# A change to a kernel

A Trainium2 kernel in Tile for eight cores. Each change is traced through the code before it is run; then its result is given, and at the end why.

## The inputs

From the reference program:

~~~python
kernel_name = 'mk_xattn_ffn_d1_seqx_r4_bb3585'
~~~

The reference program's inputs, by name, type and shape, before any split over the cores:

~~~text
x: bfloat16 [8, 256, 512]
ctx_2048: bfloat16 [8, 256, 512]
L0_xattn_ssm_kernel: bfloat16 [32, 512]
L0_xattn_D: bfloat16 [32]
L0_ffn_gate_w: bfloat16 [16, 512]
L0_ffn_w_gate: bfloat16 [16, 512, 352]
L0_ffn_w_up: bfloat16 [16, 512, 352]
L0_ffn_w_down: bfloat16 [16, 352, 512]
L0_ffn_sw_gate: bfloat16 [512, 704]
L0_ffn_sw_up: bfloat16 [512, 704]
L0_ffn_sw_down: bfloat16 [704, 512]
~~~

## The kernel

This version passes the check below. Lines that stand in the diff are not repeated here, as marked.

~~~python
import concourse.bass as bass
from concourse import mybir
from concourse.libnrt import PhysicalAddress, get_dma_mask_from_physical, logical_to_physical_core_id
from concourse.masks import make_identity
BF = mybir.dt.bfloat16
F32 = mybir.dt.float32
I32 = mybir.dt.int32
OP = mybir.AluOpType
AF = mybir.ActivationFunctionType
AX = mybir.AxisListType
G = [list(range(8))]
def input_shard_spec():
    c = ("core_a", "core_b", "hbm")
    return {
        "x": (None, c, None),
        "ctx_2048": (None, c, None),
        "L0_xattn_ssm_kernel": (c, None),
        "L0_xattn_D": (c,),
        "L0_ffn_w_gate": (c, None, None),
        "L0_ffn_w_up": (c, None, None),
        "L0_ffn_w_down": (c, None, None),
    }
def _view(ap, off, dims):
    return bass.AP(ap.tensor, ap.offset + off, [list(ap.ap[0])] + [list(d) for d in dims])
# ... lines 25 to 59 stand in the diff
        wg = sb.tile([128, 2, 4, 352], BF, name="wg")
        wu = sb.tile([128, 2, 4, 352], BF, name="wu")
        wd = sb.tile([128, 2, 3, 512], BF, name="wd")
        with tc.issue_after(wload.ins):
            nc.sync.dma_start(out=swg[:], in_=ins["L0_ffn_sw_gate"][:, :].rearrange("(c p) i -> p c i", p=128))
            nc.sync.dma_start(out=swu[:], in_=ins["L0_ffn_sw_up"][:, :].rearrange("(c p) i -> p c i", p=128))
            nc.sync.dma_start(out=swd[:, 0:5, :], in_=ins["L0_ffn_sw_down"][0:640, :].rearrange("(c p) h -> p c h", p=128))
            nc.sync.dma_start(out=swd[0:64, 5, :], in_=ins["L0_ffn_sw_down"][640:704, :])
            for e in (1, 0):
                nc.sync.dma_start(out=wg[:, e], in_=ins["L0_ffn_w_gate"][e].rearrange("(c p) i -> p c i", p=128))
# ... lines 70 to 179 stand in the diff
                y = bank([128, 320])
                for mb in range(lb + 1):
                    T.matmul(y[:], W[:, h, (lb - mb) * 128:(lb - mb + 1) * 128],
                             kv[:, mb].rearrange("p (b h) d i -> p b h (d i)", h=4)[:, :, h],
                             start=(mb == 0), stop=(mb == lb))
                S.copy(ysb[:, :, h, :], y[:].rearrange("p (b f) -> p b f", b=8))
            yv = ysb[:].rearrange("p b h (d i) -> p (b h) d i", d=5)
            z1 = sb.tile([128, 32, 5, 8], BF, name="z1", bufs=2)
            z2 = sb.tile([128, 32, 3, 8], BF, name="z2", bufs=2)
            V.tensor_tensor(z1[:], yv, bcast(q0, lb, 5), op=OP.mult)
            V.tensor_tensor(z2[:, :, 0:3:2, :], yv[:, :, 1:4:2, :], window(q1, lb, 0, 2), op=OP.mult)
            V.tensor_tensor(z2[:, :, 1, :], yv[:, :, 2, :], _view(q0[:, lb], 2, [[12, 32], [1, 8]]), op=OP.mult)
            ot = bank([128, 32, 8])
            for k in range(2):
                T.matmul(ot[:, 16 * k:16 * k + 16, :], x[:, k, lb * 128:(lb + 1) * 128], ident[:], start=(k == 0), stop=False, skip_group_check=True)
            for d in range(5):
                T.matmul(ot[:, :, d:8], ident[:], z1[:, :, d, 0:8 - d], start=False, stop=False, skip_group_check=True)
                if d:
                    T.matmul(ot[:, :, 0:d], ident[:], z1[:, :, d, 8 - d:8], start=False, stop=False, skip_group_check=True)
# ... lines 199 to 241 stand in the diff
        V.tensor_tensor(perm(em), perm(ex), snd[:], op=OP.mult)
        zs = sb.tile([128, 2, 1], F32, name="zs")
        s4 = sb.tile([128, 2, 1], F32, name="s4")
        V.tensor_reduce(zs[:, :, 0], ex[:], axis=AX.X, op=OP.add)
        V.tensor_reduce(s4[:, :, 0], em[:], axis=AX.X, op=OP.add)
# ... lines 247 to 333 stand in the diff
        for j in range(2):
            T.matmul(wep[:, j], E[0:16, j], wt[:], start=True, stop=True)
        wsel = sb.tile([128, 4, 16], F32, name="wsel")
# ... lines 337 to 345 stand in the diff
        V.tensor_scalar(tz[:], wt[:, 0], 0.0, 16384.0, op0=OP.is_equal, op1=OP.mult)
        rw = sb.tile([16, 16, 16], BF, name="rw")
        V.tensor_tensor(rw[:], _view(tz[:], 0, [[0, 16], [1, 16]]), _view(hmask[0:16], 0, [[1, 16], [0, 16]]), op=OP.mult)
        rp = bank([128, 256])
        T.matmul(rp[:], ones[0:32, :], rsel[:], start=True, stop=False)
        T.matmul(rp[:], ones[0:16, :], rw[:], start=False, stop=True)
# ... lines 352 to 372 stand in the diff
                glu(mid, blk, 128 if blk < 2 else 96, wg[:, e], wu[:, e], lambda c: xgT[:, c, e], blk * 128)
            for hf in range(2):
                d = bank([128, 512])
                for blk in range(3):
                    n = 128 if blk < 2 else 96
                    T.matmul(d[:], mid[0:n, blk, hf * 128:(hf + 1) * 128], wd[0:n, e, blk], start=(blk == 0), stop=(blk == 2))
                wc = wcol[:, hf, e:e + 1]
                if e == 1:
                    S.activation(eo[:, e, hf], d[:], AF.Copy, scale=wc)
                else:
                    m = bank([128, 512])
                    for sbk in range(2):
                        T.matmul(m[:], dup[:, sbk, hf * 128:(hf + 1) * 128], eo[:, 1, sbk], start=(sbk == 0), stop=(sbk == 1))
                    ms = sb.tile([128, 512], F32, name="ms", bufs=2)
                    S.copy(ms[:], m[:])
                    V.scalar_tensor_tensor(eo[:, e, hf], d[:], wc, ms[:], op0=OP.mult, op1=OP.add)
                sc = P.indirect_dma_start(out=ypart[:, :], out_offset=bass.IndirectOffsetOnAxis(ap=sidi[:, hf, e:e + 1], axis=0),
                                          in_=eo[:, e, hf], in_offset=None, bounds_check=2047, oob_is_err=False)
# ... lines 391 to 420 stand in the diff
~~~

## The check

Each version is built for the chip and then run in the instruction-level simulator with its race detector on. The run must end, and the outputs must be finite and agree with the reference within bounds. A version can fail by a data race, a semaphore race, a deadlock, NaN or inf, wrong values, a read of memory that it has not written, or a refusal by the build. The simulator fills memory that was never written with NaN and refuses most reads of bytes that still belong to an earlier tile. Tile gives a tile its slot at its first write; tiles of one tag take their slots in the order in which the code first writes them, while other ready work may be reordered; a deadlock over slots is found when the kernel is built.

## Change 1, to the kernel above

~~~diff
--- before.py
+++ after.py
@@ -25,35 +25,48 @@
 def kernel(tc, ins, outs):
     nc = tc.nc
     out = outs[0]
-    x_d, c_d = ins["x"], ins["ctx_2048"]
-    agbuf = nc.dram_tensor("agbuf", [2048, 512], BF)
+    x_d, c_d, ker = ins["x"], ins["ctx_2048"], ins["L0_xattn_ssm_kernel"]
+    ROW = 516
+    agbuf = nc.dram_tensor("agbuf", [2048, ROW], BF)
     ypart = nc.dram_tensor("ypart", [2048, 512], BF)
-    kp = nc.dram_tensor("kp", [4, 640], BF)
+    kp = nc.dram_tensor("kp", [4, 256], BF)
     V, S, P, T = nc.vector, nc.scalar, nc.gpsimd, nc.tensor
     with tc.sbuf_pool(name="sb", bufs=1) as sb, tc.psum_pool(name="ps", bufs=1) as pp:
         def bank(shape, dt=F32):
             return pp.tile(shape, dt, name="bank", tag="bank", bufs=6)
         ctx = sb.tile([128, 2, 512], BF, name="ctx")
         x = sb.tile([128, 2, 512], BF, name="x")
-        kpad = sb.tile([4, 640], BF, name="kpad")
-        kin = sb.tile([4, 512], BF, name="kin")
-        dcol = sb.tile([4, 1], BF, name="dcol")
+        kz = sb.tile([4, 128], BF, name="kz")
+        db = sb.tile([128, 4], BF, name="db")
+        W = sb.tile([128, 4, 512], BF, name="W")
+        gw = sb.tile([16, 512], BF, name="gw")
+        wz = sb.tile([128, 512], BF, name="wz")
         flat = lambda d: d[:, :, :].rearrange("b c l -> (b c) l").rearrange("(k p) l -> p k l", p=128)
-        nc.sync.dma_start(out=kin[:], in_=ins["L0_xattn_ssm_kernel"][:, :])
-        nc.scalar.dma_start(out=dcol[:], in_=ins["L0_xattn_D"][:].unsqueeze(1))
+        kpa, kera = kp[:, :], ker[:, :]
+        V.memset(kz[:], 0.0)
+        V.memset(wz[:], 0.0)
+        nc.sync.dma_start(out=kp[:, 128:256], in_=ker[:, 0:128])
+        nc.scalar.dma_start(out=kp[:, 0:128], in_=kz[:])
         nc.sync.dma_start(out=ctx[:], in_=flat(c_d))
         nc.scalar.dma_start(out=x[:], in_=flat(x_d))
-        gw = sb.tile([16, 512], BF, name="gw")
+        nc.sync.dma_start(out=W[:, :, 0:128], in_=bass.AP(kpa.tensor, 1, [[1, 128], [256, 4], [1, 128]]))
+        dda = ins["L0_xattn_D"][:]
+        nc.scalar.dma_start(out=db[:], in_=bass.AP(dda.tensor, dda.offset, [[0, 128], [1, 4]]))
+        wload = nc.sync.dma_start(out=W[:, :, 128:512], in_=bass.AP(kera.tensor, kera.offset + 1, [[1, 128], [512, 4], [1, 384]]))
         nc.scalar.dma_start(out=gw[:], in_=ins["L0_ffn_gate_w"][:, :])
-        V.memset(kpad[:], 0.0)
-        V.tensor_copy(kpad[:, 128:640], kin[:])
-        V.tensor_add(kpad[:, 128:129], kin[:, 0:1], dcol[:])
-        nc.sync.dma_start(out=kp[:, :], in_=kpad[:])
-        W = sb.tile([128, 4, 512], BF, name="W")
-        kpa = kp[:, :]
-        wload = nc.sync.dma_start(out=W[:], in_=bass.AP(kpa.tensor, 1, [[1, 128], [640, 4], [1, 512]]))
+        def warm(n, src, rhs):
+            t = bank([128, 512])
+            for _ in range(n):
+                T.matmul(t[:], src, rhs, start=True, stop=True, skip_group_check=True)
+        warm(9, wz[:, 0:128], wz[:])
         ident = sb.tile([128, 128], BF, name="ident")
         make_identity(nc, ident[:])
+        ones = sb.tile([128, 128], BF, name="ones")
+        P.memset(ones[:], 1.0)
+        anti = sb.tile([128, 128], BF, name="anti")
+        P.affine_select(out=anti[:], in_=ones[:], pattern=[[1, 128]], compare_op=OP.is_equal, fill=0.0, base=-127, channel_multiplier=1)
+        DJ = sb.tile([128, 4, 128], BF, name="DJ")
+        P.tensor_tensor(DJ[:], _view(anti[:], 0, [[0, 4], [1, 128]]), _view(db[:], 0, [[1, 4], [0, 128]]), op=OP.mult)
         swg = sb.tile([128, 4, 704], BF, name="swg")
         swu = sb.tile([128, 4, 704], BF, name="swu")
         swd = sb.tile([128, 6, 512], BF, name="swd")
@@ -70,110 +83,74 @@
                 nc.sync.dma_start(out=wu[:, e], in_=ins["L0_ffn_w_up"][e].rearrange("(c p) i -> p c i", p=128))
                 nc.sync.dma_start(out=wd[:, e, 0:2], in_=ins["L0_ffn_w_down"][e, 0:256, :].rearrange("(c p) h -> p c h", p=128))
                 nc.sync.dma_start(out=wd[0:96, e, 2], in_=ins["L0_ffn_w_down"][e, 256:352, :])
-        def iota(name, parts, pattern, base, cm, dt=F32):
-            n = 1
-            for _, c in pattern:
-                n *= c
-            t = sb.tile([parts, n], dt, name=name)
-            P.iota(t[:], pattern=pattern, base=base, channel_multiplier=cm, allow_small_or_imprecise_dtypes=True)
-            return t
-        iota16 = iota("iota16", 128, [[1, 16], [0, 32]], 0, 0, BF)
-        iota16x = iota("iota16x", 128, [[16, 16], [0, 32]], -4096, 0, BF)
-        tvh = iota("tvh", 128, [[256, 8], [128, 2], [0, 2]], 0, 0, BF)
-        pcol = iota("pcol", 128, [[0, 1]], 0, 1)
-        lov = iota("lov", 128, [[-1, 16]], 16, 1, I32)
-        ev0 = iota("ev0", 32, [[1, 8], [0, 16]], 0, -1)
-        hv = iota("hv", 32, [[1, 16]], 0, -1)
-        ones = sb.tile([128, 128], BF, name="ones")
-        Tlt = sb.tile([128, 128], BF, name="Tlt")
-        Bm = sb.tile([128, 128], BF, name="Bm")
-        AmB = sb.tile([128, 128], BF, name="AmB")
-        P.memset(ones[:], 1.0)
-        v4 = lambda t: t[:].rearrange("p (a b) -> p a b", a=4)
-        P.affine_select(out=v4(Tlt), in_=v4(ones), pattern=[[32, 4], [0, 32]], compare_op=OP.is_gt, fill=0.0, base=0, channel_multiplier=-1)
-        P.affine_select(out=v4(Bm), in_=v4(ones), pattern=[[-32, 4], [0, 32]], compare_op=OP.is_ge, fill=0.0, base=0, channel_multiplier=1)
-        P.affine_select(out=v4(Bm), in_=v4(Bm), pattern=[[32, 4], [0, 32]], compare_op=OP.is_ge, fill=0.0, base=31, channel_multiplier=-1)
-        P.affine_select(out=AmB[:], in_=Bm[:], pattern=[[-1, 128]], compare_op=OP.is_ge, fill=0.0, base=0, channel_multiplier=1)
-        P.tensor_scalar(AmB[:], AmB[:], -1.0, None, op0=OP.mult)
-        I4k = sb.tile([128, 128], BF, name="I4k")
-        V.tensor_scalar(I4k[:], ident[:], -4096.0, None, op0=OP.mult)
-        lomask = sb.tile([128, 16], F32, name="lomask")
-        V.tensor_scalar(lov[:], lov[:], 15, None, op0=OP.bitwise_and)
-        V.tensor_scalar(lomask[:], lov[:], 0.0, None, op0=OP.is_equal)
-        E = sb.tile([32, 2, 128], BF, name="E")
-        etmp = sb.tile([32, 128], BF, name="etmp")
-        for hf in range(2):
-            V.tensor_scalar(E[:, hf], ev0[:], float(-8 * hf), None, op0=OP.is_equal)
-            V.tensor_scalar(etmp[:], ev0[:], float(-8 * hf - 16), None, op0=OP.is_equal)
-            V.tensor_add(E[:, hf], E[:, hf], etmp[:])
-        hmask = sb.tile([32, 16], F32, name="hmask")
-        htmp = sb.tile([32, 16], F32, name="htmp")
-        V.tensor_scalar(hmask[:], hv[:], 0.0, None, op0=OP.is_equal)
-        V.tensor_scalar(htmp[:], hv[:], -16.0, None, op0=OP.is_equal)
-        V.tensor_add(hmask[:], hmask[:], htmp[:])
-        rgate = sb.tile([128, 4, 8], F32, name="rgate")
-        V.memset(rgate[:], 1.0)
-        V.memset(rgate[:, :, 0:1], 0.0)
-        zer = sb.tile([128, 2048], BF, name="zer")
-        P.memset(zer[:], 0.0)
-        every = sb.tile([128, 8, 2, 512], BF, name="every")
-        P.memset(every[:], 0.0)
-        gs = sb.tile([16, 1], F32, name="gs")
-        gc = sb.tile([16, 512], BF, name="gc")
-        V.tensor_reduce(gs[:], gw[:], axis=AX.X, op=OP.add)
-        V.tensor_scalar(gs[:], gs[:], 1.0 / 512, None, op0=OP.mult)
-        V.tensor_scalar(gc[:], gw[:], gs[:], None, op0=OP.subtract)
-        gwp = bank([128, 4, 16], BF)
-        for c in range(4):
-            T.transpose(gwp[:, c], gc[:, c * 128:(c + 1) * 128], ident[0:16, 0:16])
-        gwT = sb.tile([128, 4, 16], BF, name="gwT")
-        V.tensor_copy(gwT[:], gwp[:])
         mhalf = sb.tile([128, 2], F32, name="mhalf")
         V.memset(mhalf[:], -0.5)
-        def layernorm(dst, src, nm, stat_src=None):
-            st = sb.tile([128, 2, 6], F32, name=nm + "st")
-            mv = sb.tile([128, 2, 2], F32, name=nm + "mv")
-            rs = sb.tile([128, 2], F32, name=nm + "rs")
-            for k in range(2):
-                V.bn_stats(st[:, k], (stat_src or src)[:, k])
-                V.bn_aggr(mv[:, k], st[:, k])
-            V.tensor_scalar(rs[:], mv[:, :, 1], 1e-5, None, op0=OP.add)
-            P.tensor_tensor(rs[:], rs[:], mhalf[:], op=OP.pow)
-            for k in range(2):
-                V.tensor_scalar(dst[:, k], src[:, k], mv[:, k, 0:1], rs[:, k:k + 1], op0=OP.subtract, op1=OP.mult)
-            return rs
-        def transposed(src):
-            t = bank([128, 4, 256], BF)
-            for lb in range(4):
-                for k in range(2):
-                    T.transpose(t[:, lb, k * 128:(k + 1) * 128], src[:, k, lb * 128:(lb + 1) * 128], ident[:])
-            return t
         def extended(src, nm):
-            ps = transposed(src)
-            pv = ps[:].rearrange("p l (g i) -> p l g i", i=8)
             e0 = sb.tile([128, 4, 32, 12], BF, name=nm + "e0")
             e1 = sb.tile([128, 4, 32, 12], BF, name=nm + "e1")
-            S.copy(e0[:, :, :, 0:8], pv)
-            V.tensor_copy(e0[:, :, :, 8:12], pv[:, :, :, 0:4])
-            V.tensor_copy(e1[:, :, :, 0:7], pv[:, :, :, 1:8])
-            S.copy(e1[:, :, :, 7:10], pv[:, :, :, 0:3])
+            for hb in range(2):
+                t = bank([128, 2, 256], BF)
+                for lb in range(2):
+                    for k in range(2):
+                        T.transpose(t[:, lb, k * 128:(k + 1) * 128], src[:, k, (2 * hb + lb) * 128:(2 * hb + lb + 1) * 128], ident[:])
+                pv = t[:].rearrange("p l (g i) -> p l g i", i=8)
+                sl = slice(2 * hb, 2 * hb + 2)
+                S.copy(e0[:, sl, :, 0:8], pv)
+                V.tensor_copy(e1[:, sl, :, 0:7], pv[:, :, :, 1:8])
+                V.tensor_copy(e0[:, sl, :, 8:12], pv[:, :, :, 0:4])
+                S.copy(e1[:, sl, :, 7:10], pv[:, :, :, 0:3])
             return e0, e1
-        ctxr = sb.tile([128, 2, 512], BF, name="ctxr")
-        V.tensor_copy(ctxr[:].rearrange("p k (b l) -> p (k b) l", l=128), _view(ctx[:], 127, [[128, 8], [-1, 128]]))
-        k0, k1 = extended(ctxr, "k")
-        q = sb.tile([128, 2, 512], BF, name="q")
-        layernorm(q, x, "ln1")
-        q0, q1 = extended(q, "q")
         def window(t, blk, d0, nd):
             return _view(t[:, blk], d0, [[12, 32], [2, nd], [1, 8]])
         def bcast(t, blk, nd):
             return _view(t[:, blk], 0, [[12, 32], [0, nd], [1, 8]])
+        ctxr = sb.tile([128, 2, 512], BF, name="ctxr")
+        V.tensor_copy(ctxr[:].rearrange("p k (b l) -> p (k b) l", l=128), _view(ctx[:], 127, [[128, 8], [-1, 128]]))
+        k0, k1 = extended(ctxr, "k")
         kv = sb.tile([128, 4, 32, 5, 8], BF, name="kv")
-        for mb in range(4):
+        def products(mb):
             eng = P if mb == 3 else V
-            eng.tensor_tensor(kv[:, mb, :, 0:5:2, :], bcast(k0, mb, 3), window(k0, mb, 0, 3), op=OP.mult)
-            eng.tensor_tensor(kv[:, mb, :, 1:5:2, :], bcast(k0, mb, 2), window(k1, mb, 0, 2), op=OP.mult)
+            o = eng.tensor_tensor(kv[:, mb, :, 0:5:2, :], bcast(k0, mb, 3), window(k0, mb, 0, 3), op=OP.mult)
+            return eng.tensor_tensor(kv[:, mb, :, 1:5:2, :], bcast(k0, mb, 2), window(k1, mb, 0, 2), op=OP.mult)
+        products(0)
+        V.tensor_tensor(W[:, :, 0:128], W[:, :, 0:128], DJ[:], op=OP.add)
+        q = sb.tile([128, 2, 512], BF, name="q")
+        st = sb.tile([128, 2, 6], F32, name="ln1st")
+        mv = sb.tile([128, 2, 2], F32, name="ln1mv")
+        rs = sb.tile([128, 2], F32, name="ln1rs")
+        for k in range(2):
+            V.bn_stats(st[:, k], x[:, k])
+            V.bn_aggr(mv[:, k], st[:, k])
+        V.tensor_scalar(rs[:], mv[:, :, 1], 1e-5, None, op0=OP.add)
+        P.tensor_tensor(rs[:], rs[:], mhalf[:], op=OP.pow)
+        for k in range(2):
+            V.tensor_scalar(q[:, k], x[:, k], mv[:, k, 0:1], rs[:, k:k + 1], op0=OP.subtract, op1=OP.mult)
+        q0, q1 = extended(q, "q")
+        products(1)
+        products(2)
+        kv3 = products(3)
+        gs = sb.tile([16, 1], F32, name="gs")
+        gc = sb.tile([16, 512], BF, name="gc")
+        gwT = sb.tile([128, 4, 16], BF, name="gwT")
+        rcv = sb.tile([128, 8, 2, 2], BF, name="rcv")
+        rcw = sb.tile([128, 8, 2, 2], BF, name="rcw")
+        snd = sb.tile([128, 8, 2, 2], BF, name="snd")
+        snw = sb.tile([128, 8, 2, 2], BF, name="snw")
         x2T = sb.tile([128, 4, 256], BF, name="x2T")
+        x2 = sb.tile([128, 2, 512], BF, name="x2")
+        stat = sb.tile([128, 2, 4], BF, name="stat")
+        st2 = sb.tile([128, 2, 2, 6], F32, name="ln2st")
+        mv2 = sb.tile([128, 2, 2], F32, name="ln2mv")
+        rs2 = sb.tile([128, 2], F32, name="ln2rs")
+        fin = [pp.tile([128, 512], F32, name="fin%d" % k) for k in range(2)]
+        lgp = bank([128, 2, 16])
+        m8 = sb.tile([128, 2, 8], F32, name="m8")
+        perm = lambda t: t[:].rearrange("p k (s e) -> p s k e", e=2)
+        f2 = lambda t: t[:].rearrange("p r k e -> p r (k e)")
+        agv = agbuf[:, :].rearrange("(r k p) h -> p r k h", p=128, k=2)
+        cc1 = tc.collective(replica_groups=G, shared_outs=[rcv[:], agbuf[:, :], rcw[:]], sems=5)
+        cc = cc1.__enter__()
+        incs = [None] * 5
         for lb in range(4):
             ysb = sb.tile([128, 8, 4, 40], BF, name="ysb", bufs=2)
             for h in range(4):
@@ -199,43 +176,143 @@
             for d in range(3):
                 T.matmul(ot[:], ident[:], z2[:, :, d, :], start=False, stop=(d == 2), skip_group_check=True)
             S.copy(x2T[:, lb], ot[:].rearrange("p g j -> p (g j)"))
-        lgp = bank([128, 2, 16])
-        for k in range(2):
-            for c in range(4):
-                T.matmul(lgp[:, k], x2T[:, c, k * 128:(k + 1) * 128], gwT[:, c], start=(c == 0), stop=(c == 3))
-        lg = sb.tile([128, 2, 16], F32, name="lg")
-        V.tensor_copy(lg[:], lgp[:])
-        m8 = sb.tile([128, 2, 8], F32, name="m8")
-        for k in range(2):
-            V.max(m8[:, k], lg[:, k])
-        snd = sb.tile([128, 8, 2, 2], BF, name="snd")
-        snw = sb.tile([128, 8, 2, 2], BF, name="snw")
-        rcv = sb.tile([128, 8, 2, 2], BF, name="rcv")
-        rcw = sb.tile([128, 8, 2, 2], BF, name="rcw")
-        perm = lambda t: t[:].rearrange("p k (s e) -> p s k e", e=2)
-        f2 = lambda t: t[:].rearrange("p r k e -> p r (k e)")
-        V.tensor_tensor(snd[:], perm(lg), _view(m8[:], 3, [[0, 8], [8, 2], [0, 2]]), op=OP.is_ge)
-        x2p = bank([128, 2, 512], BF)
-        for lb in range(4):
+            if lb == 0:
+                V.tensor_reduce(gs[:], gw[:], axis=AX.X, op=OP.add)
+                V.tensor_scalar(gs[:], gs[:], 1.0 / 512, None, op0=OP.mult)
+                V.tensor_scalar(gc[:], gw[:], gs[:], None, op0=OP.subtract)
+                gwp = bank([128, 4, 16], BF)
+                for c in range(4):
+                    T.transpose(gwp[:, c], gc[:, c * 128:(c + 1) * 128], ident[0:16, 0:16])
+                V.tensor_copy(gwT[:], gwp[:])
             for k in range(2):
-                T.transpose(x2p[:, k, lb * 128:(lb + 1) * 128], x2T[:, lb, k * 128:(k + 1) * 128], ident[:])
-        x2 = sb.tile([128, 2, 512], BF, name="x2")
-        S.copy(x2[:], x2p[:])
-        xn = sb.tile([128, 2, 512], BF, name="xn")
-        rs2 = layernorm(xn, x2, "ln2", x2p)
-        cc1 = tc.collective(replica_groups=G, shared_outs=[rcv[:], agbuf[:, :], rcw[:]], sems=3)
-        cc = cc1.__enter__()
-        i0 = cc.remote_dma_broadcast_einops(f2(rcv), f2(snd), remote_sem=cc.sems[0], rearrange="R p S f -> S p R f")
-        i1 = cc.remote_dma_broadcast_einops(
-            agbuf[:, :].rearrange("(r k p) h -> p r k h", p=128, k=2), xn[:], remote_sem=cc.sems[1], repeat="R p k h -> S p R k h")
-        agtrig = cc.last_trigger
-        for qd in range(4):
-            z = nc.sync.dma_start(
-                out=ypart[512 * qd:512 * (qd + 1), :].rearrange("(p r) h -> p (r h)", p=128), in_=zer[:])
-            tc.add_manual_dep(z.ins, agtrig.ins.name, mybir.DependencyInfo(mybir.DependencyClass.Sync, mybir.DependencyReason.DATA),
-                              reason="the zeros give way to the token exchange")
+                T.matmul(lgp[:, k], x2T[:, lb, k * 128:(k + 1) * 128], gwT[:, lb], start=(lb == 0 and k == 0), stop=(lb == 3), skip_group_check=True)
+            if lb == 3:
+                for k in range(2):
+                    V.max(m8[:, k], lgp[:, k])
+                V.tensor_tensor(snd[:], perm(lgp), _view(m8[:], 3, [[0, 8], [8, 2], [0, 2]]), op=OP.is_ge)
+                incs[0] = cc.remote_dma_broadcast_einops(f2(rcv), f2(snd), remote_sem=cc.sems[0], rearrange="R p S f -> S p R f")
+            for k in range(2):
+                T.matmul(fin[k][:, lb * 128:(lb + 1) * 128], x2T[:, lb, k * 128:(k + 1) * 128], ident[:], start=(lb == 0), stop=True, skip_group_check=True)
+            if lb % 2:
+                hb = lb // 2
+                sl = slice(hb * 256, hb * 256 + 256)
+                S.copy(x2[:, 0, sl], fin[0][:, sl])
+                (V.tensor_copy if hb else S.copy)(x2[:, 1, sl], fin[1][:, sl])
+                incs[1 + hb] = cc.remote_dma_broadcast_einops(agv[:, :, :, sl], x2[:, :, sl], remote_sem=cc.sems[1 + hb], repeat="R p k h -> S p R k h")
+                for k in range(2):
+                    V.bn_stats(st2[:, k, hb], fin[k][:, sl])
+        statf = stat[:].bitcast(F32)
+        for k in range(2):
+            V.bn_aggr(mv2[:, k], st2[:, k].rearrange("p c s -> p (c s)"))
+        V.tensor_scalar(rs2[:], mv2[:, :, 1], 1e-5, None, op0=OP.add)
+        P.tensor_tensor(rs2[:], rs2[:], mhalf[:], op=OP.pow)
+        V.tensor_copy(statf[:, :, 0], mv2[:, :, 0])
+        V.tensor_copy(statf[:, :, 1], rs2[:])
+        incs[3] = cc.remote_dma_broadcast_einops(agv[:, :, :, 512:516], stat[:], remote_sem=cc.sems[3], repeat="R p k h -> S p R k h")
+        def iota(name, parts, pattern, base, cm, dt=F32):
+            n = 1
+            for _, c in pattern:
+                n *= c
+            t = sb.tile([parts, n], dt, name=name)
+            P.iota(t[:], pattern=pattern, base=base, channel_multiplier=cm, allow_small_or_imprecise_dtypes=True)
+            return t
+        with tc.issue_after(kv3.ins):
+            iotah = iota("iotah", 128, [[1, 16], [0, 16]], -256, 0, BF)
+            iotal = iota("iotal", 128, [[2, 16], [0, 16]], -15, 0, BF)
+            tvh = iota("tvh", 128, [[256, 8], [128, 2]], 0, 0, BF)
+            pcol = iota("pcol", 128, [[0, 1]], 0, 1)
+            lov = iota("lov", 128, [[-1, 16]], 16, 1, I32)
+            ev0 = iota("ev0", 32, [[1, 8], [0, 16]], 0, -1)
+            hv = iota("hv", 32, [[1, 16]], 0, -1)
+            Tlt = sb.tile([128, 128], BF, name="Tlt")
+            Bm = sb.tile([128, 128], BF, name="Bm")
+            AmB = sb.tile([128, 128], BF, name="AmB")
+            on16 = sb.tile([128, 128], BF, name="on16")
+            P.memset(on16[:], 0.0625)
+            v4 = lambda t: t[:].rearrange("p (a b) -> p a b", a=4)
+            P.affine_select(out=v4(Tlt), in_=v4(on16), pattern=[[32, 4], [0, 32]], compare_op=OP.is_gt, fill=0.0, base=0, channel_multiplier=-1)
+            P.affine_select(out=v4(Bm), in_=v4(on16), pattern=[[-32, 4], [0, 32]], compare_op=OP.is_ge, fill=0.0, base=0, channel_multiplier=1)
+            P.affine_select(out=v4(Bm), in_=v4(Bm), pattern=[[32, 4], [0, 32]], compare_op=OP.is_ge, fill=0.0, base=31, channel_multiplier=-1)
+            P.affine_select(out=AmB[:], in_=Bm[:], pattern=[[-1, 128]], compare_op=OP.is_ge, fill=0.0, base=0, channel_multiplier=1)
+            zer = sb.tile([128, 2048], BF, name="zer")
+            P.memset(zer[:], 0.0)
+            every = sb.tile([128, 8, 2, 512], BF, name="every")
+            for r in range(8):
+                P.memset(every[:, r], 0.0)
+        V.tensor_scalar(iotal[:], iotal[:], 0.03125, None, op0=OP.mult)
+        V.tensor_scalar(AmB[:], AmB[:], -1.0, None, op0=OP.mult)
+        Ia = sb.tile([128, 128], BF, name="Ia")
+        Ib = sb.tile([128, 128], BF, name="Ib")
+        V.tensor_scalar(Ia[:], ident[:], -256.0, None, op0=OP.mult)
+        V.tensor_scalar(Ib[:], ident[:], -0.46875, None, op0=OP.mult)
+        lomask = sb.tile([128, 16], F32, name="lomask")
+        V.tensor_scalar(lov[:], lov[:], 15, None, op0=OP.bitwise_and)
+        V.tensor_scalar(lomask[:], lov[:], 0.0, None, op0=OP.is_equal)
+        E = sb.tile([32, 2, 128], BF, name="E")
+        etmp = sb.tile([32, 2, 128], BF, name="etmp")
+        for hf in range(2):
+            V.tensor_scalar(E[:, hf], ev0[:], float(-8 * hf), None, op0=OP.is_equal)
+            V.tensor_scalar(etmp[:, hf], ev0[:], float(-8 * hf - 16), None, op0=OP.is_equal)
+        V.tensor_add(E[:], E[:], etmp[:])
+        hmask = sb.tile([32, 16], F32, name="hmask")
+        htmp = sb.tile([32, 16], F32, name="htmp")
+        V.tensor_scalar(hmask[:], hv[:], 0.0, None, op0=OP.is_equal)
+        V.tensor_scalar(htmp[:], hv[:], -16.0, None, op0=OP.is_equal)
+        V.tensor_add(hmask[:], hmask[:], htmp[:])
+        rgate = sb.tile([128, 4, 8], F32, name="rgate")
+        V.memset(rgate[:], 1.0)
+        V.memset(rgate[:, :, 0:1], 0.0)
+        Mf = sb.tile([128, 4, 8], BF, name="Mf")
+        inc_ = sb.tile([128, 4, 8], BF, name="inc_")
+        V.tensor_copy(Mf[:], f2(rcv).rearrange("p r a -> p a r"))
+        fl = lambda t: t[:].rearrange("p a r -> p (a r)")
+        V.tensor_tensor_scan(fl(inc_), fl(rgate), fl(Mf), 0.0, op0=OP.mult, op1=OP.add)
+        rk = bank([128, 2, 8, 2])
+        msk = rcv[:].rearrange("p r k e -> p e r k")
+        ri = inc_[:].rearrange("p (k e) r -> p e r k", e=2)
+        last = lambda ks: _view(inc_[:], 7, [[8, 2], [0, 8], [16, ks]])
+        T.matmul(rk[:], Ia[:], msk, start=True, stop=False, skip_group_check=True)
+        T.matmul(rk[:], Ib[:], msk, start=False, stop=False, skip_group_check=True)
+        T.matmul(rk[:], AmB[:], msk, start=False, stop=False, skip_group_check=True)
+        T.matmul(rk[:], Bm[:], ri, start=False, stop=False, skip_group_check=True)
+        T.matmul(rk[:], Tlt[:], last(2), start=False, stop=False, skip_group_check=True)
+        T.matmul(rk[:, :, :, 1], on16[:], _view(inc_[:], 7, [[8, 2], [0, 8]]), start=False, stop=True, skip_group_check=True)
+        lo = sb.tile([128, 2, 16], BF, name="lo")
+        hi = sb.tile([128, 2, 16], BF, name="hi")
+        rkf = rk[:].rearrange("p e r k -> p e (r k)")
+        RND = 12582912.0
+        V.tensor_scalar(hi[:], rkf, RND, RND, op0=OP.add, op1=OP.subtract)
+        V.tensor_tensor(lo[:], rkf, hi[:], op=OP.subtract)
+        ohl = sb.tile([128, 2, 16, 16], BF, name="ohl")
+        ohh = sb.tile([128, 2, 16, 16], BF, name="ohh")
+        hs = sb.tile([128, 2, 2, 16, 16], BF, name="hs")
+        hw = sb.tile([128, 2, 16, 16], BF, name="hw")
+        c3 = lambda t: t[:].rearrange("p (a c) -> p a c", c=16)
+        digits = lambda t: _view(t[:], 0, [[0, 16], [1, 16]])
+        tab = sb.tile([32, 2, 16], BF, name="tab")
+        esel = sb.tile([128, 2, 2, 16], F32, name="esel")
+        idx = sb.tile([128, 2, 2], I32, name="idx")
+        xg = sb.tile([128, 2, 2, ROW], BF, name="xg")
+        gath = []
+        for e in (1, 0):
+            ec = lambda t: _view(t[:, e], 0, [[0, 16], [1, 16]])
+            V.tensor_tensor(ohh[:, e], ec(hi), c3(iotah), op=OP.is_equal)
+            S.activation(hs[:, e, 1], ohh[:, e], AF.Copy, scale=pcol[:])
+            V.tensor_tensor(ohl[:, e], ec(lo), c3(iotal), op=OP.is_equal)
+            V.tensor_tensor(hs[:, e, 0], ohh[:, e], digits(tvh), op=OP.mult)
+            tp = bank([32, 16])
+            hsv = hs[:, e].rearrange("p j a c -> p (j a) c")
+            for n in range(16):
+                T.matmul(tp[:], hsv[:, :, n], ohl[:, e, :, n], start=(n == 0), stop=(n == 15))
+            V.tensor_copy(tab[:, e], tp[:])
+            ep = bank([128, 2, 16])
+            for j in range(2):
+                T.matmul(ep[:, j], E[:, j], tab[:, e], start=True, stop=True)
+            V.tensor_tensor(esel[:, e], ep[:], _view(lomask[:], 0, [[0, 2], [1, 16]]), op=OP.mult)
+            with nc.allow_low_precision(reason="one integer below 2048 among zeros"):
+                V.tensor_reduce(idx[:, e], esel[:, e], axis=AX.X, op=OP.add)
         ex = sb.tile([128, 2, 16], F32, name="ex")
-        V.tensor_tensor(ex[:], lg[:], m8[:, :, 0:1].broadcast_to([128, 2, 16]), op=OP.subtract)
+        V.tensor_tensor(ex[:], lgp[:], m8[:, :, 0:1].broadcast_to([128, 2, 16]), op=OP.subtract)
         for k in range(2):
             S.activation(ex[:, k], ex[:, k], AF.Exp, scale=rs2[:, k:k + 1])
         em = sb.tile([128, 2, 16], F32, name="em")
@@ -247,87 +324,34 @@
         V.scalar_tensor_tensor(s4[:], zs[:], 1e-20, s4[:], op0=OP.mult, op1=OP.add)
         V.reciprocal(s4[:], s4[:])
         V.tensor_tensor(snw[:], perm(em), _view(s4[:], 0, [[0, 8], [1, 2], [0, 2]]), op=OP.mult)
-        i2 = cc.remote_dma_broadcast_einops(f2(rcw), f2(snw), remote_sem=cc.sems[2], rearrange="R p S f -> S p R f")
-        cc.wait_inc(cc.sems[0], i0, acquire=[rcv[:]])
-        cc.wait_inc(cc.sems[1], i1, acquire=[agbuf[:, :]])
-        cc.wait_inc(cc.sems[2], i2, acquire=[rcw[:]])
+        incs[4] = cc.remote_dma_broadcast_einops(f2(rcw), f2(snw), remote_sem=cc.sems[4], rearrange="R p S f -> S p R f")
+        cc.wait_inc(cc.sems[0], incs[0], acquire=[rcv[:]])
+        cc.wait_inc(cc.sems[1], incs[1], acquire=[agbuf[:, :]])
+        cc.wait_inc(cc.sems[2], incs[2], acquire=[agbuf[:, :]])
+        cc.wait_inc(cc.sems[3], incs[3], acquire=[agbuf[:, :]])
+        cc.wait_inc(cc.sems[4], incs[4], acquire=[rcw[:]])
         cc1.__exit__(None, None, None)
-        Mf = sb.tile([128, 4, 8], BF, name="Mf")
-        inc_ = sb.tile([128, 4, 8], BF, name="inc_")
-        V.tensor_copy(Mf[:], f2(rcv).rearrange("p r a -> p a r"))
-        fl = lambda t: t[:].rearrange("p a r -> p (a r)")
-        V.tensor_tensor_scan(fl(inc_), fl(rgate), fl(Mf), 0.0, op0=OP.mult, op1=OP.add)
-        rk = bank([128, 8, 4])
-        T.matmul(rk[:], I4k[:], f2(rcv), start=True, stop=False, skip_group_check=True)
-        T.matmul(rk[:], AmB[:], f2(rcv), start=False, stop=False, skip_group_check=True)
-        T.matmul(rk[:], Bm[:], inc_[:].rearrange("p a r -> p r a"), start=False, stop=False, skip_group_check=True)
-        T.matmul(rk[:], Tlt[:], _view(inc_[:], 7, [[0, 8], [8, 4]]), start=False, stop=False, skip_group_check=True)
-        T.matmul(rk[:, :, 2:4], ones[:], _view(inc_[:], 7, [[0, 8], [8, 2]]), start=False, stop=True, skip_group_check=True)
-        vi = sb.tile([128, 32], I32, name="vi")
-        loi = sb.tile([128, 32], I32, name="loi")
-        hii = sb.tile([128, 32], I32, name="hii")
-        lo = sb.tile([128, 32], BF, name="lo")
-        hi = sb.tile([128, 32], BF, name="hi")
-        V.tensor_copy(vi[:], rk[:].rearrange("p r a -> p (r a)"))
-        V.tensor_scalar(hii[:], vi[:], -16, None, op0=OP.bitwise_and)
-        V.tensor_scalar(loi[:], vi[:], 15, None, op0=OP.bitwise_and)
-        V.tensor_copy(hi[:], hii[:])
-        V.tensor_copy(lo[:], loi[:])
-        bc = lambda t: _view(t[:], 0, [[0, 16], [1, 32]])
-        c3 = lambda t: t[:].rearrange("p (a c) -> p a c", c=32)
-        ohl = sb.tile([128, 16, 32], BF, name="ohl")
-        ohh = sb.tile([128, 16, 32], BF, name="ohh")
-        hs = sb.tile([128, 2, 16, 32], BF, name="hs")
-        hw = sb.tile([128, 16, 32], BF, name="hw")
-        V.tensor_tensor(ohh[:], bc(hi), c3(iota16x), op=OP.is_equal)
-        V.tensor_tensor(hs[:, 0], ohh[:], bc(tvh), op=OP.mult)
-        V.tensor_scalar(hs[:, 1], ohh[:], pcol[:], None, op0=OP.mult)
-        V.tensor_tensor(ohl[:], bc(lo), c3(iota16), op=OP.is_equal)
-        tab = sb.tile([32, 2, 16], BF, name="tab")
-        tp = bank([32, 2, 16])
-        hsv = hs[:].rearrange("p j a c -> p (j a) c")
-        for e in (1, 0):
-            for n in range(16):
-                T.matmul(tp[:, e], hsv[:, :, 2 * n + e], ohl[:, :, 2 * n + e], start=(n == 0), stop=(n == 15))
-        V.tensor_copy(tab[:], tp[:])
-        ep = bank([128, 2, 2, 16])
-        for j in range(2):
-            T.matmul(ep[:, j], E[:, j], tab[:], start=True, stop=True)
-        esel = sb.tile([128, 4, 16], F32, name="esel")
-        V.tensor_tensor(esel[:], ep[:].rearrange("p j e l -> p (j e) l"), _view(lomask[:], 0, [[0, 4], [1, 16]]), op=OP.mult)
-        idx = sb.tile([128, 2, 2], I32, name="idx")
-        with nc.allow_low_precision(reason="one integer below 2048 among zeros"):
-            V.tensor_reduce(idx[:].rearrange("p j e -> p (j e)"), esel[:], axis=AX.X, op=OP.add)
-        xg = sb.tile([128, 2, 2, 512], BF, name="xg")
         for e in (1, 0):
             for hf in range(2):
-                P.indirect_dma_start(out=xg[:, e, hf], out_offset=None, in_=agbuf[:, :],
-                                     in_offset=bass.IndirectOffsetOnAxis(ap=idx[:, hf, e:e + 1], axis=0))
-        xnp = transposed(xn)
-        xnT = sb.tile([128, 4, 256], BF, name="xnT")
-        V.tensor_copy(xnT[:], xnp[:])
-        smid = sb.tile([128, 6, 256], BF, name="smid")
-        def glu(mid, blk, n, wgv, wuv, rhs, i0):
-            gu = bank([128, 2, 256])
-            for j, w in enumerate((wgv, wuv)):
-                for c in range(4):
-                    T.matmul(gu[0:n, j], w[:, c, i0:i0 + n], rhs(c), start=(c == 0), stop=(c == 3))
-            sg = sb.tile([128, 256], BF, name="sg", bufs=3)
-            S.activation(sg[0:n], gu[0:n, 0], AF.Silu)
-            V.tensor_tensor(mid[0:n, blk], sg[0:n], gu[0:n, 1], op=OP.mult)
-        for blk in range(6):
-            glu(smid, blk, 128 if blk < 5 else 64, swg, swu, lambda c: xnT[:, c], blk * 128)
-        fin = [pp.tile([128, 512], F32, name="fin%d" % k) for k in range(2)]
-        for k in range(2):
-            T.matmul(fin[k][:], ident[:], x2[:, k], start=True, stop=False, skip_group_check=True)
-            for blk in range(6):
-                n = 128 if blk < 5 else 64
-                T.matmul(fin[k][:], smid[0:n, blk, k * 128:(k + 1) * 128], swd[0:n, blk], start=False, stop=False, skip_group_check=True)
-        V.tensor_tensor(hw[:], ohh[:], _view(rcw[:], 0, [[0, 16], [1, 32]]), op=OP.mult)
+                g = P.indirect_dma_start(out=xg[:, e, hf], out_offset=None, in_=agbuf[:, :],
+                                         in_offset=bass.IndirectOffsetOnAxis(ap=idx[:, e, hf:hf + 1], axis=0))
+                gath.append(g)
+        for qd in range(4):
+            z = nc.sync.dma_start(
+                out=ypart[512 * qd:512 * (qd + 1), :].rearrange("(p r) h -> p (r h)", p=128), in_=zer[:])
+            tc.add_manual_dep(z.ins, gath[1].ins.name, mybir.DependencyInfo(mybir.DependencyClass.Sync, mybir.DependencyReason.DATA),
+                              reason="the zeros give way to the token exchange")
+        xgn = sb.tile([128, 2, 2, 512], BF, name="xgn")
+        xgT = sb.tile([128, 4, 2, 256], BF, name="xgT")
+        for e in (1, 0):
+            for hf in range(2):
+                sv = xg[:, e, hf, 512:516].bitcast(F32)
+                V.tensor_scalar(xgn[:, e, hf], xg[:, e, hf, 0:512], sv[:, 0:1], sv[:, 1:2], op0=OP.subtract, op1=OP.mult)
         wp = bank([16, 2, 16])
         for e in (1, 0):
+            V.tensor_tensor(hw[:, e], ohh[:, e], _view(rcw[:], e, [[0, 16], [2, 16]]), op=OP.mult)
             for n in range(16):
-                T.matmul(wp[:, e], hw[:, :, 2 * n + e], ohl[:, :, 2 * n + e], start=(n == 0), stop=(n == 15))
+                T.matmul(wp[:, e], hw[:, e, :, n], ohl[:, e, :, n], start=(n == 0), stop=(n == 15), skip_group_check=True)
         wt = sb.tile([16, 2, 16], BF, name="wt")
         V.tensor_copy(wt[:], wp[:])
         wep = bank([128, 2, 2, 16])
@@ -337,9 +361,10 @@
         V.tensor_tensor(wsel[:], wep[:].rearrange("p j e l -> p (j e) l"), _view(lomask[:], 0, [[0, 4], [1, 16]]), op=OP.mult)
         wcol = sb.tile([128, 2, 2], F32, name="wcol")
         V.tensor_reduce(wcol[:].rearrange("p j e -> p (j e)"), wsel[:], axis=AX.X, op=OP.add)
+        idxv = idx[:].rearrange("p e j -> p j e")
         sidx = sb.tile([128, 2, 2], F32, name="sidx")
         V.tensor_scalar(sidx[:], wcol[:], 0.0, 16384.0, op0=OP.is_equal, op1=OP.mult)
-        V.tensor_tensor(sidx[:], sidx[:], idx[:], op=OP.add)
+        V.tensor_tensor(sidx[:], sidx[:], idxv, op=OP.add)
         rsel = sb.tile([32, 16, 16], BF, name="rsel")
         V.tensor_tensor(rsel[:], _view(tab[:], 0, [[0, 16], [1, 16]]), _view(hmask[:], 0, [[1, 16], [0, 16]]), op=OP.mult)
         tz = sb.tile([16, 16], BF, name="tz")
@@ -352,21 +377,28 @@
         dup = sb.tile([128, 2, 256], BF, name="dup")
         dcnt = sb.tile([128, 2], F32, name="dcnt")
         bval = sb.tile([128, 2], F32, name="bval")
-        V.scalar_tensor_tensor(bval[:], sidx[:, :, 1], 2.0, idx[:, :, 1], op0=OP.mult, op1=OP.subtract)
+        V.scalar_tensor_tensor(bval[:], sidx[:, :, 1], 2.0, idx[:, 1], op0=OP.mult, op1=OP.subtract)
         for hf in range(2):
             V.tensor_scalar(dup[:, hf], rp[:], bval[:, hf:hf + 1], 0.0, op0=OP.is_equal, op1=OP.add, accum_out=dcnt[:, hf:hf + 1])
         V.scalar_tensor_tensor(sidx[:, :, 1], dcnt[:], 16384.0, sidx[:, :, 1], op0=OP.mult, op1=OP.add)
         sidi = sb.tile([128, 2, 2], I32, name="sidi")
         V.tensor_copy(sidi[:], sidx[:])
-        xgT = sb.tile([128, 4, 2, 256], BF, name="xgT")
+        def glu(mid, blk, n, wgv, wuv, rhs, i0):
+            gu = bank([128, 2, 256])
+            for j, w in enumerate((wgv, wuv)):
+                for c in range(4):
+                    T.matmul(gu[0:n, j], w[:, c, i0:i0 + n], rhs(c), start=(c == 0), stop=(c == 3))
+            sg = sb.tile([128, 256], BF, name="sg", bufs=3)
+            S.activation(sg[0:n], gu[0:n, 0], AF.Silu)
+            V.tensor_tensor(mid[0:n, blk], sg[0:n], gu[0:n, 1], op=OP.mult)
         eo = sb.tile([128, 2, 2, 512], BF, name="eo")
         scat = []
-        for e in (1, 0):
+        def expert(e):
             for cp in range(2):
                 t = bank([128, 2, 256], BF)
-                for c in range(2):
-                    for hf in range(2):
-                        T.transpose(t[:, c, hf * 128:(hf + 1) * 128], xg[:, e, hf, (cp * 2 + c) * 128:(cp * 2 + c + 1) * 128], ident[:])
+                for hf in range(2):
+                    for c in range(2):
+                        T.transpose(t[:, c, hf * 128:(hf + 1) * 128], xgn[:, e, hf, (cp * 2 + c) * 128:(cp * 2 + c + 1) * 128], ident[:])
                 (V.tensor_copy if cp else S.copy)(xgT[:, cp * 2:cp * 2 + 2, e], t[:])
             mid = sb.tile([128, 3, 256], BF, name="mid%d" % e)
             for blk in range(3):
@@ -391,30 +423,48 @@
                 for o in scat:
                     tc.declare_no_dep(sc.ins, o.ins, reason="the scatters write different rows")
                 scat.append(sc)
+        expert(1)
+        expert(0)
+        xn = sb.tile([128, 2, 512], BF, name="xn")
+        for k in range(2):
+            V.tensor_scalar(xn[:, k], x2[:, k], mv2[:, k, 0:1], rs2[:, k:k + 1], op0=OP.subtract, op1=OP.mult)
+        xnT = sb.tile([128, 4, 256], BF, name="xnT")
+        for hb in range(2):
+            t = bank([128, 2, 256], BF)
+            for c in range(2):
+                for k in range(2):
+                    T.transpose(t[:, c, k * 128:(k + 1) * 128], xn[:, k, (2 * hb + c) * 128:(2 * hb + c + 1) * 128], ident[:])
+            S.copy(xnT[:, 2 * hb:2 * hb + 2], t[:])
+        smid = sb.tile([128, 6, 256], BF, name="smid")
+        for blk in range(6):
+            glu(smid, blk, 128 if blk < 5 else 64, swg, swu, lambda c: xnT[:, c], blk * 128)
+        for k in range(2):
+            for blk in range(6):
+                n = 128 if blk < 5 else 64
+                T.matmul(fin[k][:], smid[0:n, blk, k * 128:(k + 1) * 128], swd[0:n, blk], start=False, stop=False, skip_group_check=True)
         yr = [sb.tile([128, 8, 512], BF, name="yr%d" % k) for k in range(2)]
         yv = ypart[:, :].rearrange("(r k p) h -> k p r h", p=128, k=2)
-        with tc.collective(replica_groups=G, shared_outs=[t[:] for t in yr], sems=2) as cc:
+        fo = [sb.tile([128, 512], BF, name="fo%d" % k) for k in range(2)]
+        with tc.collective(replica_groups=G, shared_outs=[t[:] for t in yr] + [every[:]], sems=4) as cc:
             incs = [cc.remote_dma_broadcast_einops(yr[k][:], yv[k], remote_sem=cc.sems[k], rearrange="R p S h -> S p R h") for k in range(2)]
+            warm(36, eo[:, 0, 1, 0:128], eo[:, 0, 1])
             for k in range(2):
                 cc.wait_inc(cc.sems[k], incs[k], acquire=[yr[k][:]])
-        fo = [sb.tile([128, 512], BF, name="fo%d" % k) for k in range(2)]
-        for k in range(2):
-            for r in range(8):
-                T.matmul(fin[k][:], ident[:], yr[k][:, r], start=False, stop=(r == 7), skip_group_check=True)
-            (S.copy if k else V.tensor_copy)(fo[k][:], fin[k][:])
-        with tc.collective(replica_groups=G, shared_outs=[every[:]], sems=2) as cc:
-            for k in range(2):
+                for r in range(8):
+                    T.matmul(fin[k][:], ident[:], yr[k][:, r], start=False, stop=(r == 7), skip_group_check=True)
+                V.tensor_copy(fo[k][:, 0:256], fin[k][:, 0:256])
+                S.copy(fo[k][:, 256:512], fin[k][:, 256:512])
                 for arm in tc.SwitchCoreId([mybir.EngineType.Pool]):
                     rank = arm.logical % 8
                     root = logical_to_physical_core_id(arm.logical - rank, arm.node_id_4, trn_type="TRN2")
                     mask = get_dma_mask_from_physical(arm.pa.phys, root)
                     engs = [e for e in range(16) if mask >> e & 1][-8:]
                     pa = PhysicalAddress.from_phys(root)
-                    cc.remote_dma(every[:, rank, k], fo[k][:], remote_sem=cc.sems[k], pid=pa.pnc, routing_id=pa.rid,
+                    cc.remote_dma(every[:, rank, k], fo[k][:], remote_sem=cc.sems[2 + k], pid=pa.pnc, routing_id=pa.rid,
                                   dma_engine_mask=sum(1 << e for e in engs))
                     if rank == 0:
-                        cc.wait_inc(cc.sems[k], 64, acquire=[every[:, :, k]])
+                        cc.wait_inc(cc.sems[2 + k], 64, acquire=[every[:, :, k]])
         ov = out[:, :, :].rearrange("(k b) (r j) h -> k b j r h", k=2, r=8)
         for k in range(2):
             for b in range(4):
-                [nc.sync, nc.scalar][b % 2].dma_start(out=ov[k, b], in_=every[b * 32:(b + 1) * 32, :, k, :])
+                nc.sync.dma_start(out=ov[k, b], in_=every[b * 32:(b + 1) * 32, :, k, :])
~~~

### Trace

1. The diff, hunk by hunk.
   - Hunk 1: `agbuf` rows go from 512 to 516, `kp` becomes [4,256], `W` is loaded in two parts, and `db`, `wz`, `warm`, `anti` and `DJ` appear.
   - Hunk 2: the constants move later, and `extended` works in halves. `lgp` is taken early, `cc1` opens before the `lb` loop with 5 semaphores, and `shared_outs` are `rcv`, `agbuf`, `rcw`.
   - Hunk 3: `lgp`, `fin`, `x2` and the first three broadcasts are filled inside the loop. `stat`, the constants, `rk`, `hi`/`lo`, `tab` and `idx` follow.
   - Hunk 4: the five waits and `cc1.__exit__`, then the gathers, the zeros and `xgn`.
   - Hunks 5 and 6: indices of `idx`; `glu` moves here, and `xgT` is now filled from `xgn`.
   - Hunk 7: `expert(1)`, `expert(0)`, the shared FFN, and one closing collective with 4 semaphores.

2. Does the `W` load stay in bounds? For columns 0 to 127 the source is `kp` offset 1 + p + 256h + j. The greatest index is 1+127+768+127 = 1023, of 1024. For columns 128 to 511 it is 1+127+1536+383 = 2047, of 2048. Both parts give kernel[p+j-127], with the zeros of `kz` below 0. `anti` is one at p+j = 127, where kernel[0] sits, so `DJ` adds D there. This closes.

3. PSUM count: tag `bank` has 6 slots and `fin0`, `fin1` one each, which makes 8 banks. `lgp` is first written at lb = 0, after `gwp`, and is held until `ex`. Five slots go on turning meanwhile, and each of `y`, `ot`, `rk`, `tp`, `ep` is read soon by an engine that does not wait for a later bank. The warm tile is only written, by TensorE. No slot cycle appears.

4. Do the groups in `lgp` spoil each other? `start=(lb == 0 and k == 0)` clears the bits of the bank once. At lb=0, k=1 the bits of columns 16 to 31 are clear, so that write overwrites; lb = 1 to 3 add. The Trainium skill's PSUM page gives this idiom: first_mm only on the first matmul in the bank, with disjoint columns. It closes.

5. `fin[k]`: lb=0 starts and writes columns 0 to 127. lb=1, 2, 3 find clear bits in their columns and overwrite. Then `swd` and `yr` add with `start=False` on set bits. S and V read the bank between; Tile serialises accesses of two engines to one bank. It closes.

6. Rank digits: `on16` makes each count 1/16. For a selected token of rank 35 the value is -256 + 35/16 - 15/32 = -254.28125. Adding and subtracting 12582912 rounds it to -254 = -256 + 2. `lo` is -0.28125 = (2·3-15)/32, which is `iotal` at 3. For rank 0 `hi` is -256 and `lo` -15/32. All are exact in bf16. Unselected tokens have `hi` ≥ 0 or near it, away from -256 to -241.

7. `stat` holds two fp32 values in 4 bf16 columns. In `xg` the byte offset is (2e+hf)·1032 + 1024, a multiple of 4, so the fp32 view is aligned. `agv[:, :, :, 512:516]` fills the last four columns, so a gathered row of 516 is complete once semaphores 1, 2 and 3 have been waited for. The gathers stand after these waits. It closes.

8. Who writes `rcv` before its first read? The writes are remote: `incs[0] = cc.remote_dma_broadcast_einops(f2(rcv), f2(snd), remote_sem=cc.sems[0], ...)` at lb=3, on every core into every core's `rcv`. The printed readers are `V.tensor_copy(Mf[:], f2(rcv)...)` and three matmuls on `msk`, a view of `rcv`. The wait that orders the arrival is `cc.wait_inc(cc.sems[0], incs[0], acquire=[rcv[:]])`.

9. Position of that wait: it stands after `incs[4]`, which stands after `snw`, `ex`, `idx`, `tab`, `rk` and `Mf`. In the code before the change, all waits and `__exit__` came first and `Mf` after them. The index block moved ahead of the waits, and no copy of the wait on `cc.sems[0]` moved with it.

10. Could another line order it? The local chain `lgp` → `snd` → broadcast covers this core's send, and says nothing about the arrival of seven other cores' rows. `rcv` has no local write between `cc1.__enter__()` and `Mf`, so Tile's access history gives the copy no producer that stands for the arrival. The later `acquire` comes after the reads in code order, so it can only wait for them. The other four waits sit at the same late place. The DMA page of the Trainium skill says that what shows landed data is the full semaphore increment, waited for. No such wait precedes `Mf`.

11. First and last trips: core 0's `Mf` copy may run as soon as VectorE reaches it, even before `snd` has been sent, since it needs nothing from it. Core 7's write into core 0's `rcv[:, 7]` may land before, during or after. The three `rk` matmuls have the same exposure. If the copy runs first it sees never-written bytes; on any schedule the pair of accesses is unordered.

12. Remaining places, briefly. `rcw` is read by `hw` after the wait on semaphore 4. `wp` has two starts in one bank, but e=1 is complete before e=0 clears bits only. The zeros wait for `gath[1]`, and the scatters write `ypart` after them. The closing collective waits for `yr[k]` before the matmuls, and for `every[:, :, k]` before the output DMA.

13. Weighing: the unordered pair, remote write against local read of `rcv`, exists on every schedule. A NaN or never-written read depends on timing, and wrong ranks would follow from either. The forecast is that the race detector reports `rcv` first, with a never-written read as the next likeliest form.

Verdict before the run: it fails with a data race (chance of passing: 6 in 100).

### Result

The version failed with a data race.

~~~text
concourse.bass_interp.WorkerRaceCondition: Worker process crashed during simulation: 1 (exit code 1), 7 (exit code 1)
Worker 1 raised bass_rust.RaceCondition: Multi-core race on rcv_225: prior op issued by core 0, current op issued by core 0 (detected on core 0)
READ(rcv_225) without proper synchronization with prior op WRITE(rcv_225) that updates collective_0_88 to 2, but this READ only waited on collective_0_88 >= 0.
Prior Instruction I-433 :  PL RemoteDMABroadcastHostgenTriggerAnt wait:S[DVE_88]>=64 out=[dt.bfloat16@rcv_225_set:[[32, 128], [1, 32]]] in=[dt.bfloat16@snd_227_set:[[32, 128], [1, 32]]] contiguous_bytes=8 remote_sem=101 remote_sem_name=collective_0_88 local_sem_update=SyncUpdate(sync_type='semaphore', id=123, ant_name='DMAHOSTGEN2_88', update_mode='sem-add-imm', update_value=16, update_reg=None) src_stride_d=8 src_stride_i=262144 src_stride_j=0 dst_stride_s=8 dst_stride_i=262144 dst_stride_j=0 dim_i=128 dim_j=1 dst_shared=False cce=0 cce_dtype=0 replica_group_size=8 port_peer_only=False  layer [cut]
Current Instruction I-511 :  PE Matmult wait:S[DMAHOSTGEN0_88]>=16 out=[dt.float32@bank_510_set:[[32, 128], [1, 32]]] in=[dt.bfloat16@rcv_225_set:[[32, 128], [1, 2], [2, 16]], dt.bfloat16@Ia_484_set:[[128, 128], [1, 128]]] start_tensor_calc=True stop_tensor_calc=False tile_size=(128, 128) tile_position=(0, 0) ldweights=False  layer=timed_kernel
Prior Instruction Traceback:
File "kernel.py", line 193, in kernel
incs[0] = cc.remote_dma_broadcast_einops(f2(rcv), f2(snd), remote_sem=cc.sems[0], rearrange="R p S f -> S p R f")
~~~

## Trying a fix

Steps 8 to 10 found this: I-511, the `Ia` matmul, reads `rcv_225` with `collective_0_88 >= 0`, against I-433, whose update makes it 2. The repair must declare the full count of `sems[0]` before `Mf`, the first reader, thereby covering the matmuls on `msk` too.

~~~diff
--- before.py
+++ after.py
@@ -265,4 +265,5 @@
         Mf = sb.tile([128, 4, 8], BF, name="Mf")
         inc_ = sb.tile([128, 4, 8], BF, name="inc_")
+        cc.wait_inc(cc.sems[0], incs[0], acquire=[rcv[:]])
         V.tensor_copy(Mf[:], f2(rcv).rearrange("p r a -> p a r"))
         fl = lambda t: t[:].rearrange("p a r -> p (a r)")
@@ -326,5 +327,4 @@
         V.tensor_tensor(snw[:], perm(em), _view(s4[:], 0, [[0, 8], [1, 2], [0, 2]]), op=OP.mult)
         incs[4] = cc.remote_dma_broadcast_einops(f2(rcw), f2(snw), remote_sem=cc.sems[4], rearrange="R p S f -> S p R f")
-        cc.wait_inc(cc.sems[0], incs[0], acquire=[rcv[:]])
         cc.wait_inc(cc.sems[1], incs[1], acquire=[agbuf[:, :]])
         cc.wait_inc(cc.sems[2], incs[2], acquire=[agbuf[:, :]])
~~~

The `Mf` copy and all matmuls on `msk` now follow the acquire, so each waits for all senders' rows. Each core sends `snd` without needing `rcv`, so the earlier wait should close no cycle, even though `incs[4]` is issued later. No tile or bank is added. The remaining risk is a second fault hidden by the first, foremost the three acquires of the whole `agbuf`, or the scatter and closing exchange. Chance of passing: 77 in 100.

The patched version produced NaN or inf.

~~~text
concourse.bass_interp.WorkerFailure: Worker process crashed during simulation: 4 (exit code 1)
Worker 4 raised bass_rust.NonfiniteError: stat_231 has 2 nan elements, 0.1953125%
~~~

### A second try, on top of the first

The `rcv` race is gone, and a fault it hid shows. The message names `stat_231` on worker 4 with 2 NaN elements, 0.1953125%, hence 2 of 1024: the tile counted as 128·2·4 bf16 values. Change 1 writes fp32 mean and scale through `stat[:].bitcast(F32)` and sends the bf16 tile. Each low mantissa half then counts as a bf16 number; 254 of 65536 patterns are NaN, so 512 halves give about 2. For the fp32 view, step 7 checked only alignment. The rows of `agbuf` and `xg` would carry the same patterns. The repair must send true bf16 numbers: a rounded value and its remainder in the same four columns, added in fp32 after the gather. Changing only the tile's dtype would leave the bf16 rows faulty.

~~~diff
--- before.py
+++ after.py
@@ -202,11 +202,12 @@
                 for k in range(2):
                     V.bn_stats(st2[:, k, hb], fin[k][:, sl])
-        statf = stat[:].bitcast(F32)
         for k in range(2):
             V.bn_aggr(mv2[:, k], st2[:, k].rearrange("p c s -> p (c s)"))
         V.tensor_scalar(rs2[:], mv2[:, :, 1], 1e-5, None, op0=OP.add)
         P.tensor_tensor(rs2[:], rs2[:], mhalf[:], op=OP.pow)
-        V.tensor_copy(statf[:, :, 0], mv2[:, :, 0])
-        V.tensor_copy(statf[:, :, 1], rs2[:])
+        V.tensor_copy(stat[:, :, 0], mv2[:, :, 0])
+        V.tensor_copy(stat[:, :, 1], rs2[:])
+        V.tensor_tensor(stat[:, :, 2], mv2[:, :, 0], stat[:, :, 0], op=OP.subtract)
+        V.tensor_tensor(stat[:, :, 3], rs2[:], stat[:, :, 1], op=OP.subtract)
         incs[3] = cc.remote_dma_broadcast_einops(agv[:, :, :, 512:516], stat[:], remote_sem=cc.sems[3], repeat="R p k h -> S p R k h")
         def iota(name, parts, pattern, base, cm, dt=F32):
@@ -343,9 +344,10 @@
                               reason="the zeros give way to the token exchange")
         xgn = sb.tile([128, 2, 2, 512], BF, name="xgn")
+        sv = sb.tile([128, 2, 2, 2], F32, name="sv")
         xgT = sb.tile([128, 4, 2, 256], BF, name="xgT")
         for e in (1, 0):
             for hf in range(2):
-                sv = xg[:, e, hf, 512:516].bitcast(F32)
-                V.tensor_scalar(xgn[:, e, hf], xg[:, e, hf, 0:512], sv[:, 0:1], sv[:, 1:2], op0=OP.subtract, op1=OP.mult)
+                V.tensor_tensor(sv[:, e, hf], xg[:, e, hf, 512:514], xg[:, e, hf, 514:516], op=OP.add)
+                V.tensor_scalar(xgn[:, e, hf], xg[:, e, hf, 0:512], sv[:, e, hf, 0:1], sv[:, e, hf, 1:2], op0=OP.subtract, op1=OP.mult)
         wp = bank([16, 2, 16])
         for e in (1, 0):
~~~

All four columns now hold finite bf16 numbers for finite statistics, through the send, `agbuf` and the gather. Rounded value plus remainder restores roughly 16 bits, ample before `xgn` is rounded to bf16. `sv` adds 32 bytes per partition and no bank. A mixed-type subtraction already stands in `lo`. The chief risk is a later fault still hidden, in the `agbuf` acquires or the closing exchange. Chance of passing: 77 in 100.

The patched version passed the check.

The pass confirms both edits together: `Mf` and the `msk` matmuls now wait for the full count, and the statistics travel as finite bf16 numbers. That cures the race and adds no more order than its readers need; the patched version was not run on a chip. The second edit answers only the simulator's finite check: the fp32 bits travelled by plain copies and were read back through an fp32 view, so nothing shown here makes them a fault on a chip. It gives up the exact fp32 mean and scale for a bf16 pair. That the repair "must send true bf16 numbers" is not shown either, since a separate fp32 buffer for the statistics was not tried. Not tested: that changing only the tile's dtype "would leave the bf16 rows faulty".

## Why change 1 failed

`cc.wait_inc(cc.sems[0], incs[0], acquire=[rcv[:]])` executes nothing; of the accesses of `rcv`, it makes only those written after it wait. Each of the eight senders adds 2, so all rows have landed at 16. In the kernel before the change, the waits and `cc1.__exit__` stood before `Mf`, and that protected its readers.

The second fault has its own rule, which the run's message supports: the finite check took the elements of `stat` in bf16, as the send reads them, so fp32 bits read as bf16 can count as NaN although the fp32 numbers are finite. Before the change, the normalised `xn` itself was sent in bf16, and no statistics travelled.

On a chip (not run) the harm of the race is real: nothing holds the matmul for the peers' rows, and the Trainium skill's DMA page says only the full increment shows landed data, so ranks could come from stale bytes.

The trace in hindsight. The forecast of a data race on `rcv` was right, by the right cause. Steps 8 and 9 decided it: the readers of `rcv` stand before its wait.

Step 10 is false in "`rcv` has no local write between `cc1.__enter__()` and `Mf`": the message's prior write is core 0's own push, with `rcv_225` as output. The same step's "so it can only wait for them" is loose: the `cc.wait_inc` itself executes nothing. Step 11 leans on the first claim where it says that the `Mf` copy needs nothing from the send. The conclusion stands, since the read waited for 0 of the 16 counts.

Step 7 counts bytes and alignment rightly, but its "It closes" came too soon: it did not ask what the fp32 halves are as bf16 numbers, and the first try's run failed there. The sums in steps 2 and 6 recount correctly. The patched version keeps those lines and passed, so nothing in the runs speaks against them.

To carry over. When code is moved around a collective, check that each access that relies on the received data still stands after the `cc.wait_inc` whose `acquire=` names that buffer, because the declaration orders only accesses written after it. When values are packed into a tile of another dtype, check also whether their bits are finite in that dtype, since this simulator's finite check can refuse them and alignment alone does not show it.
